# Bidirectional gated recurrence layers with normalization, followed by a feed-forward block

A Trainium2 kernel in raw Bass, and a series of changes to it. Each change is traced through the code, then its result is given.

The kernel runs eight batches through four layers of forward and backward gated scans, then through a fused projection and a feed-forward stage. A slot loop software-pipelines the jobs: TensorE does gate matmuls (`mm`) and transposes (`tokens`, `back`), ScalarE does activations, normalization and the high parts of split operands (`gates`, `norm`, `feature`), and VectorE does blends, scans, statistics and the low parts (`blend`, `scan`, `stats`, `low`). These transposes rotate through five PSUM banks, `RING`; `USERS` fixes the order of the users, `BANK` gives each its position, and `claim` waits until the user five positions earlier has been read. Every engine has its own instruction stream, and semaphores such as `s_t2`, `s_ah`, `s_al` and `s_nt` order them, with wait values taken from tables (`T2N`, `HIGHS`, `LOWS`, `NORMED`) that are meant to match the order of the calls.

## The inputs

The reference program's inputs, by name, type and shape:

~~~text
x: float32 [8, 512, 512]
ctx_1024: float32 [8, 512, 512]
cond_1024: float32 [8, 512]
L0_xcond_fusion_W: float32 [512, 1024]
L0_xcond_fusion_b: float32 [512]
L0_xcond_ln_gamma: float32 [512]
L0_xcond_ln_beta: float32 [512]
L0_ffn_W_fc: float32 [2048, 512]
L0_ffn_ln_w: float32 [2048]
L0_ffn_ln_b: float32 [2048]
L0_ffn_W_proj: float32 [512, 2048]
~~~

## The kernel

This version passes the check below. Parts that the changes do not touch are left out, as marked.

~~~python
from contextlib import ExitStack
import concourse.bass as bass
from concourse import mybir
F32 = mybir.dt.float32
F32R = mybir.dt.float32r
BF16 = mybir.dt.bfloat16
F16 = mybir.dt.float16
ALU = mybir.AluOpType
ACT = mybir.ActivationFunctionType
AX_X = mybir.AxisListType.X
RADD = bass.bass_isa.ReduceOp.add
NB = 8
S = 512
HID = 2048
L = 4
KC = 4
EPS = 1e-5
NU = 4 * NB
NC = HID // 128
NX1 = 9
LIFT = 2.0 ** 23
FALL_AT = (2, 3, 12)
LAST_ADDS = (0, 1, 2, 7)
LEFT = NB * NC - 2 - len(FALL_AT)
def behind(j):
    c = j - (NB - 1) * NC
    return None if j < 2 or c in FALL_AT else j - 2 - sum(f <= c for f in FALL_AT)
BUFFER = [j % 3 if j < (NB - 1) * NC else (j - (NB - 1) * NC + 3) % 8 for j in range(NB * NC)]
FORMER = [max([i for i in range(j) if BUFFER[i] == BUFFER[j]], default=None) for j in range(NB * NC)]
FUSE_AT = (2, 5, 8, 11)
JOBS = [
# ... lines 32 to 40 left out
NJ = len(JOBS)
JOB = {j: k for k, j in enumerate(JOBS)}
FIRST = [JOB[(b, 0, 0)] for b in range(NB)]
ORDER = [0, 1, None] + list(range(2, NJ))
SLOTS = range(6, len(ORDER) + 5)
TAILS = [(b, d, l) for b, dd, l in JOBS for d in ((0, 1) if l == 0 else (dd,))]
TAIL = {t: n for n, t in enumerate(TAILS)}
def place(t):
    return 2 * (t[0] % 2) + t[1]
def job(s):
    return ORDER[s] if 0 <= s < len(ORDER) else None
def tail(s):
    return None if job(s) is None or job(s) == NJ - 1 else TAIL[JOBS[job(s)]]
def tail_b(s):
    return TAIL[(JOBS[job(s)][0], 1, 0)] if job(s) is not None and JOBS[job(s)][2] == 0 else None
def batch(s):
    return JOBS[job(s)][0] if job(s) is not None and JOBS[job(s)][2] == 0 else None
LAST = len(TAILS) - 1
RING_SLOT = [("B", "x", -2, 2), ("B", "b", 3, 2), ("B", "f", 2, 2), ("B", "f", 2, 0), ("B", "f", 2, 1),
    ("B", "x", -1, 0), ("B", "b", 3, 3), ("B", "f", 2, 3), ("B", "b", 3, 1), ("B", "x", -1, 1), ("B", "b", 3, 0),
    ("T", "f", 1, 0), ("T", "b", 1, 0), ("T", "b", 2, 1), ("T", "f", 1, 1), ("B", "x", -2, 3)]
NORM_SLOT = [("b", 4, 0), ("f", 4, 1), ("x", -1, 0), ("f", 3, 0), ("b", 4, 1)]
FEAT_SLOT = [("b", 5, 2), ("x", 1, 0), ("f", 4, 2), ("f", 4, 0), ("f", 4, 1), ("x", 1, 3), ("b", 5, 3), ("f", 4, 3),
    ("b", 5, 1), ("b", 5, 0), ("x", 1, 1), ("x", -1, 2)]
LOW_SLOT = [("f", 4, 2), ("x", 0, 2), ("x", 1, 3), ("x", 1, 0), ("f", 4, 0), ("f", 4, 1), ("b", 5, 3), ("b", 5, 1),
    ("f", 4, 3), ("x", 1, 1), ("b", 5, 0), ("b", 4, 2)]
STAT_SLOT = [("f", 3, 0), ("b", 3, 0), ("b", 4, 1), ("f", 3, 1)]
INV_SLOT = [("f", 4, 1), ("f", 3, 0), ("b", 4, 1), ("b", 3, 0)]
START_RING = [("x", 0, 0), ("x", 0, 1), ("x", 0, 2), ("x", 0, 3), ("V", 1), ("V", 2), ("x", 1, 2), ("x", 1, 0),
    ("x", 1, 1), ("x", 1, 3), ("V", 3), ("T", 0, 0), ("T", 0, 1), ("T", 1, 1), ("T", 1, 0), ("h", 0, 0), ("h", 0, 1),
    ("W", 1), ("W", 2), ("h", 0, 2), ("h", 0, 3), ("h", 1, 3), ("h", 1, 0), ("h", 1, 2), ("h", 1, 1), ("T", 3, 1),
    ("T", 2, 1), ("T", 2, 0), ("T", 3, 0), ("G", 0), ("W", 3), ("h", 2, 1), ("h", 2, 2), ("h", 2, 0), ("h", 2, 3),
    ("h", 3, 2), ("h", 3, 3), ("h", 3, 1), ("T", 4, 0), ("h", 3, 0), ("T", 4, 1), ("h", 4, 2), ("h", 4, 0),
    ("h", 4, 1), ("h", 4, 3), ("T", 5, 0), ("T", 5, 1)]
START_NORM = [("x", 0, 0), ("x", 1, 0), ("h", 0, 0), ("h", 0, 1), ("h", 1, 1), ("h", 1, 0), ("h", 3, 1), ("h", 2, 1),
    ("h", 2, 0), ("h", 3, 0)]
START_FEAT = [("x", 0, 0), ("x", 0, 2), ("x", 0, 1), ("x", 0, 3), ("x", 1, 0), ("x", 1, 1), ("x", 1, 2), ("x", 1, 3),
    ("h", 0, 1), ("h", 0, 0), ("h", 0, 2), ("h", 0, 3), ("h", 1, 0), ("h", 1, 3), ("h", 1, 2), ("h", 1, 1),
    ("h", 2, 2), ("h", 2, 0), ("h", 2, 1), ("h", 2, 3)]
START_LOW = [("x", 0, 0), ("x", 0, 1), ("x", 0, 2), ("x", 0, 3), ("x", 1, 0), ("x", 1, 1), ("x", 1, 2), ("x", 1, 3),
    ("h", 0, 0), ("h", 0, 1), ("h", 0, 2), ("h", 0, 3), ("h", 1, 0), ("h", 1, 2), ("h", 1, 3), ("h", 1, 1),
    ("h", 2, 0), ("h", 2, 1), ("h", 2, 2), ("h", 2, 3), ("h", 3, 2)]
START_STAT = [("h", 0, 0), ("h", 0, 1), ("h", 1, 1), ("h", 1, 0), ("h", 3, 1), ("h", 2, 1), ("h", 2, 0), ("h", 3, 0)]
START_INV = [("h", 0, 0), ("h", 0, 1), ("h", 1, 1), ("h", 1, 0), ("h", 3, 1), ("h", 2, 1), ("h", 2, 0), ("h", 3, 0)]
WEIGHT_D = [(0, 1), (0, 0), (1, 0), (2, 1), (3, 1), (3, 3), (3, 2)]
WEIGHT_P = [(0, 2), (0, 3), (1, 3), (2, 0), (1, 2), (1, 1), (2, 3), (3, 0), (2, 2)]
def subject(who, s):
    return tail(s) if who == "f" else tail_b(s) if who == "b" else batch(s)
def order(first, pattern):
# ... lines 90 to 94 left out
    return out
def layer(b):
    return -1 if b[0] == "x" else TAILS[b[1]][2]
SUM_SLOT = 23
ROW_SLOT = (4, 7)
USERS = []
# ... lines 101 to 115 left out
BANK = {u: n for n, u in enumerate(USERS)}
T1N = {u: n for n, u in enumerate(u for u in USERS if u[0] == "T")}
T2N = {u: n for n, u in enumerate(u for u in USERS if u[0] in "xh")}
NBACK = len(T2N)
NORMED = {u: n + 1 for n, u in enumerate(u for u in order(START_NORM, NORM_SLOT) if 0 <= layer(u) < 3)}
HIGHS = {u: n + 1 for n, u in enumerate(u for u in order(START_FEAT, FEAT_SLOT) if layer(u) < 3)}
RESID = {u: n + 1 for n, u in enumerate(u for u in order(START_FEAT, FEAT_SLOT) if 0 <= layer(u) < 3)}
LOWS = {u: n + 1 for n, u in enumerate(u for u in order(START_LOW, LOW_SLOT) if layer(u) < 3)}
STATS = {u: n + 1 for n, u in enumerate(order(START_STAT, STAT_SLOT) + [("h", LAST, 0), ("h", LAST, 1)])}
INVS = {u: n + 1 for n, u in enumerate(order(START_INV, INV_SLOT) + [("h", LAST, 0), ("h", LAST, 1)])}
SHIFTS = {u: n + 1 for n, u in enumerate(u for u in INVS if layer(u) < 3)}
NTOK = {}
# ... lines 128 to 130 left out
NTOK_OF = list(NTOK)
ADDS = [sum(4 * (JOBS[j][2] > 0) for j in range(k + 1)) for k in range(NJ)]
BY_ROW = (1, 2, 3)
NPREP = 40
PREP0 = 16
ABS0 = 6
MADE = [2 * n if n < 8 else n + 8 for n in range(NPREP)]
def pixart_block(nc, x, wt, cond, fwt, fb, gamma, beta, fct, lnw, lnb, pjt, out):
    wfu = nc.dram_tensor("wfu_scratch", [2, 128, 8, 512], F32, kind="Internal").ap()
    wfc = nc.dram_tensor("wfc_scratch", [128, KC, 4, 512], F32, kind="Internal").ap()
    rows_hbm = nc.dram_tensor("rows_scratch", [3, 512], F32, kind="Internal").ap()
    sums_hbm = nc.dram_tensor("sums_scratch", [6, 512], F32, kind="Internal").ap()
    wpj = nc.dram_tensor("wpj_scratch", [128, NC, 512], F32, kind="Internal").ap()
    hs = nc.dram_tensor("hs_scratch", [NB, 128, 2 * KC, S], F32, kind="Internal").ap()
    ctx, p0, p1, p2, p3 = ExitStack(), ExitStack(), ExitStack(), ExitStack(), ExitStack()
    def sb(stack, name, shape, dt=F32):
        return stack.enter_context(nc.sbuf_tensor(name, shape, dt))
    def sem(name):
        return ctx.enter_context(nc.semaphore(name))
# ... lines 150 to 175 left out
    RAW = []
# ... lines 177 to 184 left out
    WH, WL = [], []
# ... lines 186 to 188 left out
    AH, AL = {}, {}
# ... lines 190 to 192 left out
    H = [sb(p1, f"H{s}", [128, KC, S]) for s in range(4)]
# ... lines 194 to 204 left out
    xh = [sb(p2, "xh0", [128, KC, S], F32R)]
    wbcol = sb(p2, "wbcol", [128, 2, NC])
    wcol, bcol = wbcol[:, 0, :], wbcol[:, 1, :]
    wb = sb(p2, "wb", [128, NC, 6], BF16)
    wrest = sb(p2, "wrest", [128, 2, NC])
    nmu = sb(p2, "nmu", [128, 2, 4])
    msum = sb(p2, "msum", [128, 2, 2, 4])
    msq = sb(p2, "msq", [128, 2, 4])
    vge = sb(p2, "vge", [128, 2, 4])
    veg = sb(p2, "veg", [128, 2, 4])
    rg = sb(p2, "rg", [128, 2, 4])
    sg = sb(p2, "sg", [128, 2, 4])
    sb(p2, "pad", [128, 336])
    x18 = sb(p2, "x18", [128, 512])
    sq = sb(p2, "sq", [128, 512])
    FUH = sb(p2, "FUH", [128, 8, 512], F32R)
    FUL = sb(p2, "FUL", [128, 8, 512], F32R)
    FCA = sb(p2, "FCA", [128, 2, 4, 512], F32R)
    PJA = sb(p2, "PJA", [128, 8, 512], F32R)
    FCB = sb(p2, "FCB", [128, 2, 4, 512], F32R)
    hc = [sb(p2, f"hc{i}", [128, 8, 128]) for i in range(2)]
    xr = [sb(p2, f"xr{i}", [128, 512]) for i in range(3)]
    n1 = sb(p2, "n1", [128, 512])
    PJB = sb(p2, "PJB", [128, 8, 512], F32R)
    hch = [sb(p2, f"hch{i}", [128, 8, 128], F32R) for i in range(2)]
# ... lines 230 to 238 left out
    acc = [sb(p2, f"acc{i}", [128, S]) for i in range(2)]
    acq = [sb(p2, f"acq{i}", [128, S]) for i in range(2)]
    cB = sb(p2, "cB", [128, 512])
    c1 = sb(p2, "c1", [128, 512])
    x1 += [sb(p2, f"x1{i}", [128, 512]) for i in range(4, 8)] + [x18]
    gh += [xh[0][:, k, :] for k in range(4)] + [hch[0][:, 0:4, :].rearrange("p a t -> p (a t)")]
    gl += [glx[:, k, :] for k in range(4)] + [hcl[0][:, 0:4, :].rearrange("p a t -> p (a t)")]
    FC = [FCA[:, k, :, :].rearrange("p c n -> p (c n)") for k in range(2)]
    FC += [FCB[:, k, :, :].rearrange("p c n -> p (c n)") for k in range(2)]
    FC16 = [FC[k].bitcast(BF16)[:, 1::2] for k in range(4)]
    PJ = [PJA[:, k, :] for k in range(8)] + [PJB[:, k, :] for k in range(8)]
    p2.close()
    PS = [ctx.enter_context(nc.psum_tensor(f"ps{i}", [128, 512], F32)) for i in range(8)]
    GATE = PS[0:3]
    RING = [PS[(7, 3, 4, 5, 6)[(i - BANK[("F", 3, 1)]) % 5]] for i in range(5)]
    TURNED, HIDDEN, PROJ = PS[0], (PS[1], PS[7]), PS[3:7]
    FUSED = {(u, h): RING[BANK[("F", u, h)] % 5] if u < 4 else PS[2] for u in range(NU) for h in range(2)}
    x_v = x.rearrange("b (i p) d -> b p i d", p=128)
    fct_v = fct.rearrange("(k p) (c n) -> p k c n", p=128, n=512)
    pjt_v = pjt.rearrange("(k p) n -> p k n", p=128)
    fwt_v = fwt.rearrange("(k p) n -> p k n", p=128)
    PIECES = [fct_v[:, k, c, :] for k in range(4) for c in range(4)] + [pjt_v[:, k, :] for k in range(16)]
    SOURCE = [fwt_v[:, k, :] for k in range(8)] + PIECES
    HOME = [wfu[i, :, k, :] for k in range(8) for i in range(2)]
    HOME += [wfc[:, k, c, :] for k in range(4) for c in range(4)] + [wpj[:, k, :] for k in range(16)]
    s_gp, s_fr = sem("s_gp"), sem("s_fr")
    s_bp, s_tot, s_mm, s_t1, s_t2 = sem("s_bp"), sem("s_tot"), sem("s_mm"), sem("s_t1"), sem("s_t2")
# ... lines 266 to 305 left out
    def stored(t):
        return 16 * (t[0] // 2 + 1)
    @block.tensor
    def _(e):
        def claim(n):
            if n < 5:
                return
            u = USERS[n - 5]
            if u[0] == "T" and layer(u) == 3:
                e.wait_ge(s_bs, 2 * STATS[("h", u[1], u[2])] - 1 + u[3])
            elif u[0] == "T":
                e.wait_ge(s_nt, 2 * NORMED[("h", u[1], u[2])] - 1 + u[3])
            elif u[0] == "F":
                e.wait_ge(f_x1, 2 * u[1] + u[2] + 1)
            elif u[0] == "G":
                e.wait_ge(s_gs, 4 * u[1] + 4)
            elif u[0] == "W":
                e.wait_ge(s_cn, 2 * u[1])
            elif u[0] == "V":
                e.wait_ge(s_rc, BY_ROW.index(u[1]) + 1)
            elif u[0] == "M":
                e.wait_ge(s_th, 2)
            else:
                e.wait_ge(s_al, LOWS[u])
        def shift(l):
            n = BANK[("W", l)]
# ... lines 332 to 344 left out
        def add_up():
            n = BANK[("M",)]
            claim(n)
            e.wait_ge(s_ss, 2)
            e.matmul(RING[n % 5][:, 0:2], ones[:].broadcast_to([128, 128]), ssum[:], start=True, stop=True).then_inc(s_tot, 1)
        def add_rows(h):
            n = BANK[("G", h)]
# ... lines 352 to 357 left out
        def mm(k, m):
            if k is None:
                return
            b, d, l = JOBS[k]
            s, i = place(JOBS[k]), 4 * k + m
            if i >= 3:
                e.wait_ge(s_sc, i - 2)
            n = 0
            for q in range(KC):
                if m == 0:
                    e.wait_ge(s_al, LOWS[("x", b, q) if l == 0 else ("h", TAIL[(b, d, l - 1)], q)])
                    if k == JOB[(0, 0, l)]:
                        if l == 0:
                            e.wait_ge(s_wa if q in (0, 3) else s_w0, (1, 1, 2, 2)[q])
                        else:
                            e.wait_ge(s_wh, 4 * l - 3 + q)
                        if (l, q) in WEIGHT_P:
                            e.wait_ge(s_wp, WEIGHT_P.index((l, q)) + 1)
                        else:
                            e.wait_ge(s_wd, WEIGHT_D.index((l, q)) + 1)
                for w, a in ((WH[l], AH[s]), (WL[l], AH[s]), (WH[l], AL[s])):
                    r = e.matmul(GATE[i % 3][:], w[:, q, m * 128:(m + 1) * 128], a[:, q, :], start=(n == 0), stop=(n == 11))
                    n += 1
            r.then_inc(s_mm, 1)
        def tokens(tau, pr):
            if tau is None:
                return
            t = TAILS[tau]
            s, k = place(t), JOB[(t[0], 0, 0)] if t[2] == 0 else JOB[t]
            if t[2] > 0:
                e.wait_ge(s_v, ADDS[k])
            elif t[1] == 0:
                e.wait_ge(s_sf, 4 * t[0] + 4)
            else:
                e.wait_ge(s_sc, 4 * k + 4)
            for i in range(2):
                n, c = BANK[("T", tau, pr, i)], (2 * pr + i) * 128
                claim(n)
                for m in range(KC):
                    r = e.transpose(RING[n % 5][:, m * 128:(m + 1) * 128], H[s][:, m, c:c + 128], ident[:])
                r.then_inc(s_t1, 1)
        def back(what, idx, m):
            if idx is None or layer((what, idx)) == 3:
                return
            n, w = BANK[(what, idx, m)], NTOK[(what, idx)] % 2
            if what == "h":
                e.wait_ge(s_nt, 2 * max(NORMED[("h", idx, 0)], NORMED[("h", idx, 1)]))
            else:
                e.wait_ge(s_xn, 4 * idx + 2)
            claim(n)
            for i in range(4):
                r = e.transpose(RING[n % 5][:, i * 128:(i + 1) * 128], ntok[w][:, i, m * 128:(m + 1) * 128], ident[:])
            r.then_inc(s_t2, 1)
        def unread(n):
            for i in range(n):
                e.transpose(GATE[2][:, 0:128], ident[:], ident[:])
        def first_back():
            for h in range(2):
# ... lines 416 to 418 left out
                for m in range(KC):
                    n = BANK[("x", 0, m)]
                    for i in (2 * h, 2 * h + 1):
                        r = e.transpose(RING[n % 5][:, i * 128:(i + 1) * 128], ntok[0][:, i, m * 128:(m + 1) * 128], ident[:])
                    if h == 1:
                        r.then_inc(s_t2, 1)
            unread(6)
        def fuse(u, h):
            e.wait_ge(f_sp, u + 1)
            if u < 4:
                claim(BANK[("F", u, h)])
            else:
                e.wait_ge(f_x1, 2 * u + h)
            if u >= 8 and u % 4 == 0 and h == 0:
                e.wait_ge(f_rd, 2 * (u // 4) - 2)
            if u == 0:
                e.wait_ge(d_fu, 32)
            if u == 4 and h == 0:
                e.wait_ge(s_sc, 4 * NJ)
                e.wait_ge(f_cs, 1)
            n = 0
            for q in range(KC * h, KC * h + KC):
                for a, w in ((hch, FUH), (hch, FUL), (hcl, FUH)):
                    r = e.matmul(FUSED[u, h][:], a[u % 2][:, q, :], w[:, q, :], start=(n == 0), stop=(n == 11))
                    n += 1
            r.then_inc(f_fu, 1)
        def feat(u):
# ... lines 446 to 449 left out
            if u >= 8 and u % 4 == 0:
                e.wait_ge(f_rd, 2 * (u // 4) - 3)
            for m in range(KC):
                r = e.transpose(TURNED[:, m * 128:(m + 1) * 128], n1[:, m * 128:(m + 1) * 128], ident[:])
# ... lines 454 to 461 left out
        def fc_three_tiles():
            e.wait_ge(f_xh, 3)
            e.wait_ge(f_xl, 3)
            e.wait_ge(d_fc, 32)
            fc_of_first(slice(0, 384))
        def fc(j):
# ... lines 468 to 471 left out
            if j == 0:
                fc_of_first(slice(384, 512)).then_inc(f_fc, 1)
                return
            if j == 1:
# ... lines 476 to 575 left out
        back("h", 2, 3)
        mm(3, 1)
        back("h", 3, 2)
        back("h", 3, 3)
        mm(3, 2)
        back("h", 3, 1)
        tokens(4, 0)
        back("h", 3, 0)
        mm(3, 3)
        tokens(4, 1)
        mm(4, 0)
        mm(4, 1)
        back("h", 4, 2)
        back("h", 4, 0)
        back("h", 4, 1)
        back("h", 4, 3)
        mm(4, 2)
        tokens(5, 0)
        tokens(5, 1)
        mm(4, 3)
        for s in SLOTS:
            if s in ROW_SLOT:
                add_rows(ROW_SLOT.index(s))
            if s == SUM_SLOT:
                add_up()
            mm(job(s), 0)
            back("x", batch(s + 2), 2)
            back("h", tail_b(s - 3), 2)
            mm(job(s), 1)
            back("h", tail(s - 2), 2)
            back("h", tail(s - 2), 0)
            back("h", tail(s - 2), 1)
            back("x", batch(s + 1), 0)
            back("h", tail_b(s - 3), 3)
            back("h", tail(s - 2), 3)
            mm(job(s), 2)
            back("h", tail_b(s - 3), 1)
            back("x", batch(s + 1), 1)
            back("h", tail_b(s - 3), 0)
            tokens(tail(s - 1), 0)
            tokens(tail_b(s - 1), 0)
            mm(job(s), 3)
            tokens(tail_b(s - 2), 1)
            tokens(tail(s - 1), 1)
            back("x", batch(s + 2), 3)
        fuse(0, 0)
        fuse(0, 1)
# ... lines 623 to 658 left out
    def _(e):
        def high_weights(k):
            e.wait_ge(d_w[0][k], 16)
            e.activation(WH[0][:, k, :], RAW[0][:, k, :], ACT.Copy).then_inc(s_wa, 1)
        def split(l, k):
            e.wait_ge(d_w[l][k], 16)
            if l == 1 and k == 0:
                e.wait_ge(d_c, 48)
            e.activation(WH[l][:, k, :], RAW[l][:, k, :], ACT.Copy, scale=gam[:, k:k + 1]).then_inc(s_wh, 1)
        def gates(k, m):
            if k is None:
                return
            b, d, l = JOBS[k]
            i = 4 * k + m
            c = i % 3
            bias = condt if l == 0 else cnd
            e.wait_ge(s_mm, i + 1)
            if i >= 5 and JOBS[(i - 5) // 4][2] == 0:
                e.wait_ge(s_sc, i - 5 + 1)
            if i >= 5 and JOBS[(i - 5) // 4][2] > 0:
                e.wait_ge(s_v, ADDS[(i - 5) // 4] - 3 + (i - 5) % 4)
            if i == 0:
                e.wait_ge(s_nc, 1)
            if m == 0 and l > 0 and k == JOB[(0, 0, l)]:
                e.wait_ge(s_cn, 2 * l)
            e.activation(yb[i % 5][:], GATE[c][:], ACT.Sigmoid, bias=ncnd[:, l, m:m + 1], scale=-1.0).then_inc(s_y, 1)
            e.activation(GATE[c][:], GATE[c][:], ACT.Tanh, bias=bias[:, l, m:m + 1]).then_inc(s_t, 1)
        def norm(tau, pr):
            if tau is None or layer(("h", tau)) == 3:
                return
            p, w = ("h", tau, pr), NTOK[("h", tau)]
            r = (STATS[p] - 1) % 8
            e.wait_ge(s_nb, SHIFTS[p])
            if w >= 2 and NORMED[p] < NORMED[("h", tau, 1 - pr)]:
                e.wait_ge(s_t2, max(T2N[(*NTOK_OF[w - 2], m)] for m in range(KC)) + 1)
            for i in range(2):
                e.activation(ntok[w % 2][:, 2 * pr + i, :], RING[BANK[("T", tau, pr, i)] % 5][:], ACT.Identity,
                             bias=nbp[:, r, i:i + 1], scale=rsp[:, r, i:i + 1]).then_inc(s_nt, 1)
        def norm_x(b):
            if b is None:
# ... lines 699 to 702 left out
            if w >= 2:
                e.wait_ge(s_t2, max(T2N[(*NTOK_OF[w - 2], m)] for m in range(KC)) + 1)
            for i in (0, 2) if b == 0 else range(4):
                if b == 0:
                    e.wait_ge(s_xb, i // 2 + 1)
                e.activation(ntok[w % 2][:, i, :], (xbuf1 if b == 1 else xbuf)[:, i, :], ACT.Identity, bias=nb[:, b % 2, i:i + 1],
                             scale=rs[:, b % 2, i:i + 1]).then_inc(s_xn, 1)
                if b == 0:
                    high_weights(3 * (i // 2))
        def feature(what, idx, m):
            if idx is None or layer((what, idx)) == 3:
                return
            u = (what, idx, m)
            n, s = BANK[u] % 5, 2 * (idx % 2) if what == "x" else place(TAILS[idx])
            e.wait_ge(s_t2, T2N[u] + 1)
            if what == "h":
                e.activation(H[s][:, m, :], RING[n][:], ACT.Identity, bias=bet[:, m:m + 1],
                             scale=gam[:, m:m + 1]).then_inc(s_h, 1)
            if what == "x" and idx >= 2:
                e.wait_ge(s_mm, 4 * JOB[(idx - 2, 0, 3)] + 4)
            e.activation(AH[s][:, m, :], RING[n][:], ACT.Copy).then_inc(s_ah, 1)
        def absolute(n):
            e.wait_ge(d_ab[n % 2], 16 * (n // 2) + 16)
            e.activation(stg2[n % 2][:], stg2[n % 2][:], ACT.Abs, accum_out=asum[:, n:n + 1]).then_inc(s_abs, 1)
        def high(n):
            r = MADE[n]
            e.wait_ge(s_ct, n + 1)
            if n == 0:
                e.wait_ge(d_row, 16 * 3)
            if r >= 3:
                e.wait_ge(d_res[r % 3], 16 * (r // 3))
            e.activation(res[r % 3][:], raw[n % 2][:], ACT.Copy).then_inc(s_ph, 1)
        def take_row(l):
            e.wait_ge(s_fr, BY_ROW.index(l) + 1)
            e.activation(bw[l], RING[BANK[("V", l)] % 5][:], ACT.Copy).then_inc(s_rc, 1)
        def sign(n):
            r = MADE[n]
            e.wait_ge(s_pl, n + 1)
            e.wait_ge(d_res[r % 3], 16 * (r // 3))
            e.activation(res[r % 3][:], stg2[n % 2][:], ACT.Sign).then_inc(s_sg, 1)
        def made(s):
            if PREP0 < s <= PREP0 + 8:
                high(s - PREP0 - 1)
            if PREP0 + 8 < s <= PREP0 + NPREP:
                sign(s - PREP0 - 1)
        def sizes(s, i):
            if ABS0 <= s < ABS0 + 16:
                absolute(2 * (s - ABS0) + i)
        def whole(u):
# ... lines 752 to 755 left out
            if u == 0:
                e.wait_ge(s_mm, 4 * JOB[(7, 0, 3)] + 4)
            e.activation(hch[i][:], hc[i][:], ACT.Copy).then_inc(f_sh, 1)
        def unit_feat(u):
            b, t = u // 4, u % 4
# ... lines 761 to 767 left out
            e.activation(xh[b % 2][:, :, t * 128:(t + 1) * 128], TURNED[:].rearrange("p (a t) -> p a t", a=KC),
                         ACT.Copy, scale=LIFT).then_inc(f_xh, 1)
        def hidden(j):
            c = j % NC
            e.wait_ge(f_fc, j + 1)
            if j >= 2:
                e.wait_ge(f_s1, j - 1)
            e.activation(g[j % 2][:], HIDDEN[j % 2][:], ACT.Gelu, scale=1.0 / LIFT).then_inc(f_g, 1)
            e.wait_ge(f_g, j + 1)
            if FORMER[j] is not None:
# ... lines 778 to 782 left out
            if j == 0:
                e.wait_ge(d_col, 32)
            e.activation(gh[BUFFER[j]][:], g[j % 2][:], ACT.Copy, scale=wcol[:, c:c + 1]).then_inc(f_hi, 1)
            if j >= 1:
                e.wait_ge(f_s2, j)
            e.activation(sq[:], g[j % 2][:], ACT.Square).then_inc(f_sq, 1)
        def evacuate(u):
# ... lines 790 to 794 left out
            if u == 0:
                e.wait_ge(f_cbo, 4)
                e.wait_ge(d_cr, 16)
            e.activation(ob[t][:], PROJ[t][:], ACT.Copy, scale=rg[:, b % 2, t:t + 1]).then_inc(f_ev, 1)
        def mean_part(u):
            e.wait_ge(f_sm, NB)
            e.wait_ge(f_s1, NB * NC)
            e.wait_ge(f_lo, NB * NC)
            e.activation(g[u % 2][:], c1[:], ACT.Copy, scale=sg[:, (NB - 1) % 2, u % 4:u % 4 + 1]).then_inc(f_mp, 1)
        for i in (1, 3):
            e.dma_start(xbuf[:, i, :], x_v[0, :, i, :]).then_inc(d_x0[i], 16)
# ... lines 806 to 858 left out
        feature("h", 2, 2)
        feature("h", 2, 0)
        feature("h", 2, 1)
        feature("h", 2, 3)
        for s in SLOTS:
            sizes(s, 0)
            norm(tail_b(s - 4), 0)
            gates(job(s - 2), 0)
            feature("h", tail_b(s - 5), 2)
            norm(tail(s - 4), 1)
            gates(job(s - 2), 1)
            feature("x", batch(s - 1), 0)
            feature("h", tail(s - 4), 2)
            feature("h", tail(s - 4), 0)
            feature("h", tail(s - 4), 1)
            feature("x", batch(s - 1), 3)
            feature("h", tail_b(s - 5), 3)
            feature("h", tail(s - 4), 3)
            feature("h", tail_b(s - 5), 1)
            feature("h", tail_b(s - 5), 0)
            gates(job(s - 2), 2)
            if s == 57:
                whole(0)
            feature("x", batch(s - 1), 1)
            sizes(s, 1)
            made(s)
            norm_x(batch(s + 1))
            norm(tail(s - 3), 0)
            gates(job(s - 2), 3)
            norm(tail_b(s - 4), 1)
# ... lines 889 to 910 left out
    def _(e):
        def blend(k, m):
            if k is None:
                return
            i = 4 * k + m
            c = i % 3
            e.wait_ge(s_t, i + 1)
            e.scalar_tensor_tensor(GATE[c][:], yb[i % 5][:], 1.0, GATE[c][:], ALU.subtract, ALU.mult, reverse0=True).then_inc(s_p, 1)
        def scan(k, m):
            if k is None:
                return
            b, d, l = JOBS[k]
            i = 4 * k + m
            c = i % 3
            e.wait_ge(s_a, i + 1)
            e.wait_ge(s_p, i + 1)
            if l > 0:
                rv = slice(None, None, -1) if d else slice(None)
                e.tensor_tensor_scan(yb[i % 5][:, rv], ab[c][:, rv], GATE[c][:, rv], 0.0, ALU.mult, ALU.add).then_inc(s_sc, 1)
                return
            s = 2 * (b % 2)
            if b >= 2 and m == 0:
                e.wait_ge(d_hs[s], stored((b - 2, 0, 3)))
                e.wait_ge(d_hs[s + 1], stored((b - 2, 1, 3)))
                e.wait_ge(s_t1, max(T1N[("T", TAIL[(b - 2, i, 3)], p, 1)] for i in (0, 1) for p in (0, 1)) + 1)
            e.tensor_tensor_scan(H[s][:, m, :], ab[c][:], GATE[c][:], 0.0, ALU.mult, ALU.add).then_inc(s_sf, 1)
            e.tensor_tensor_scan(H[s + 1][:, m, :][:, ::-1], ab[c][:, ::-1], GATE[c][:, ::-1], 0.0, ALU.mult,
                                 ALU.add).then_inc(s_sc, 1)
        def stats(tau, pr):
            if tau is None:
                return
            n = STATS[("h", tau, pr)] - 1
            r = n % 8
            for i in range(2):
                u = ("T", tau, pr, i)
                e.wait_ge(s_t1, T1N[u] + 1)
                e.bn_stats(bnp[:, r, i, 0:6], RING[BANK[u] % 5][:]).then_inc(s_bs, 1)
            for i in range(2):
                e.wait_ge(s_bs, 2 * n + i + 1)
                e.bn_aggr(mvp[:, r, i, :], bnp[:, r, i, :]).then_inc(s_ag, 1)
        def low(what, idx, m):
            if idx is None or layer((what, idx)) == 3:
                return
            u = (what, idx, m)
            s = 2 * (idx % 2) if what == "x" else place(TAILS[idx])
            e.wait_ge(s_ah, HIGHS[u])
            e.tensor_tensor(AL[s][:, m, :], RING[BANK[u] % 5][:], AH[s][:, m, :].bitcast(F32), ALU.subtract).then_inc(s_al, 1)
        def first_rows(i):
            e.wait_ge(s_xb, i // 2 + 1)
            e.tensor_scalar(ntok[0][:, i, :], xbuf[:, i, :], rs[:, 0, i:i + 1], nb[:, 0, i:i + 1], ALU.mult,
                            ALU.add).then_inc(s_xv, 1)
        def input_stats(b):
            if b is None:
                return
            r = b % 2
            if b == 0:
                e.wait_ge(s_c, 4)
                for h in range(2):
                    for i in (2 * h, 2 * h + 1):
                        e.wait_ge(d_x0[i], 16)
# ... lines 971 to 985 left out
        def high_weights(k):
            e.wait_ge(d_w[0][k], 16)
            e.tensor_copy(WH[0][:, k, :], RAW[0][:, k, :]).then_inc(s_w0, 1)
        def low_weights(l, k):
# ... lines 990 to 993 left out
            if l == 0:
                e.tensor_tensor(WL[0][:, k, :], RAW[0][:, k, :], WH[0][:, k, :].bitcast(F32), ALU.subtract).then_inc(s_wd, 1)
                return
            e.wait_ge(s_fr, BY_ROW.index(l) + 1)
            e.scalar_tensor_tensor(WL[l][:, k, :], RAW[l][:, k, :], gam[:, k:k + 1], WH[l][:, k, :].bitcast(F32), ALU.mult,
                                   ALU.subtract).then_inc(s_wd, 1)
        def biases(l):
            e.wait_ge(s_bp, l)
            e.tensor_tensor(cnd[:, l, :], RING[BANK[("W", l)] % 5][:, 0:KC], condt[:, l, :], ALU.add).then_inc(s_cn, 1)
            e.scalar_tensor_tensor(ncnd[:, l, :], RING[BANK[("W", l)] % 5][:, 0:KC], -1.0, condt[:, l, :], ALU.mult,
                                   ALU.subtract).then_inc(s_cn, 1)
        def centred(s):
            if PREP0 <= s < PREP0 + 8:
                center(s - PREP0)
        def sums_abs():
            for w in range(2):
                e.wait_ge(s_abs, 32)
                e.reduce_sum(ssum[:, w:w + 1], asum[:, 16 * w:16 * w + 16], axis=AX_X).then_inc(s_ss, 1)
        def bias_rows(h):
# ... lines 1013 to 1015 left out
            if h == 0:
                e.wait_ge(s_bp, L - 1)
            e.tensor_copy(dst, part[0:2, :]).then_inc(s_gs, 1)
            for q in range(1, KC):
                e.wait_ge(s_gs, 4 * h + q)
                e.tensor_tensor(dst, part[32 * q:32 * q + 2, :], dst, ALU.add).then_inc(s_gs, 1)
            e.wait_ge(s_gs, 4 * h + 4)
            if h == 0:
# ... lines 1024 to 1027 left out
        def center(n):
            e.wait_ge(d_raw[n % 2], 16 * (n // 2) + 16)
            e.wait_ge(d_fb, 32 if n < 4 else 48)
            e.scalar_tensor_tensor(raw[n % 2][:], raw[n % 2][:], gam[:, n % KC:n % KC + 1], fbb[:], ALU.mult,
                                   ALU.subtract).then_inc(s_ct, 1)
        def thresholds():
            e.wait_ge(s_tot, 1)
            e.tensor_scalar(th[:], RING[BANK[("M",)] % 5][:, 0:2], 1.0 / (512 * HID), 1e-6, ALU.mult, ALU.add).then_inc(s_ss, 1)
            e.wait_ge(s_ss, 3)
            e.tensor_scalar(nth[:], th[:], -0.5, None, ALU.mult).then_inc(s_th, 1)
            e.wait_ge(s_th, 1)
            e.tensor_scalar(th[:], th[:], 0.5, None, ALU.mult).then_inc(s_th, 1)
        def cut(u):
            i = u % 2
            e.wait_ge(f_sh, u + 1)
            e.tensor_tensor(hcl[i][:], hc[i][:], hch[i][:].bitcast(F32), ALU.subtract).then_inc(f_sp, 1)
        def resid(u, h):
            b, t, i, r = u // 4, u % 4, u % NX1, u % 2
# ... lines 1046 to 1068 left out
        def unit_norm(u):
            r = u % 2
            e.wait_ge(f_r1, u + 1)
            if u >= 1:
                e.wait_ge(f_t1, u)
            e.tensor_scalar(n1[:], x1[u % NX1][:], mv[:, r, 0, 0:1], rs[:, r, 0:1], ALU.subtract, ALU.mult).then_inc(f_n1, 1)
        def unit_lo(u):
            b, t = u // 4, u % 4
# ... lines 1077 to 1082 left out
            e.scalar_tensor_tensor(xl16[b % 2][:, :, sl], TURNED[:].rearrange("p (a t) -> p a t", a=KC), LIFT,
                                   xh[b % 2][:, :, sl].bitcast(F32), ALU.mult, ALU.subtract).then_inc(f_xl, 1)
        def low_part(j):
            c = j % NC
# ... lines 1087 to 1091 left out
            e.scalar_tensor_tensor(gl[BUFFER[j]][:], g[j % 2][:], wcol[:, c:c + 1], gh[BUFFER[j]][:].bitcast(F32), ALU.mult,
                                   ALU.subtract).then_inc(f_lo, 1)
        def total(j):
            b, c = j // NC, j % NC
# ... lines 1096 to 1116 left out
        def columns():
# ... lines 1118 to 1120 left out
            e.wait_ge(f_bw, 1)
            e.tensor_tensor(wrest[:], wbcol[:], piece[0], ALU.subtract).then_inc(f_bl, 1)
            e.wait_ge(f_bl, 1)
            e.tensor_copy(piece[1], wrest[:]).then_inc(f_bw, 1)
            e.wait_ge(f_bw, 2)
            e.tensor_tensor(wrest[:], wrest[:], piece[1], ALU.subtract).then_inc(f_bl, 1)
            e.wait_ge(f_bl, 2)
            e.tensor_copy(piece[2], wrest[:]).then_inc(f_bw, 1)
        def sum_rows():
            e.wait_ge(f_cc, 2)
            e.tensor_copy(ob[3][0:102, :], PS[2][0:102, :]).then_inc(f_cs, 1)
        def sum_part(q):
            if q == 1:
                e.wait_ge(f_cs, 1)
            else:
                e.wait_ge(f_cp, q - 1)
            e.tensor_tensor(ob[2][0:6, :], ob[3][32 * q:32 * q + 6, :], ob[3 if q == 1 else 2][0:6, :], ALU.add).then_inc(f_cp, 1)
        def deviation(b):
# ... lines 1139 to 1142 left out
            for i, p in enumerate((TURNED, PS[2])):
                e.wait_ge(f_st, 2 * b + 1 + i)
                e.reduce_sum(msum[:, r, i, :], p[:].rearrange("p (t n) -> p t n", t=4), axis=AX_X).then_inc(f_rd, 1)
            e.wait_ge(f_rd, 2 * b + 1)
            e.tensor_scalar(nmu[:, r, :], msum[:, r, 0, :], -1.0 / HID, None, ALU.mult).then_inc(f_mu, 1)
            e.wait_ge(f_rd, 2 * b + 2)
            e.tensor_scalar(veg[:, r, :], msum[:, r, 1, :], 1.0 / HID, EPS, ALU.mult, ALU.add).then_inc(f_vg, 1)
            e.wait_ge(f_mu, b + 1)
            e.tensor_tensor(msq[:, r, :], nmu[:, r, :], nmu[:, r, :], ALU.mult).then_inc(f_ms, 1)
            e.wait_ge(f_vg, b + 1)
            e.wait_ge(f_ms, b + 1)
            e.tensor_tensor(vge[:, r, :], veg[:, r, :], msq[:, r, :], ALU.subtract).then_inc(f_v2, 1)
        def shifted(u):
            b, t = u // 4, u % 4
            e.wait_ge(f_sm, b + 1)
            e.wait_ge(f_xc, u + 1)
            e.scalar_tensor_tensor(x1[u % NX1][:], c1[:], sg[:, b % 2, t:t + 1], x1[u % NX1][:], ALU.mult,
                                   ALU.add).then_inc(f_xb, 1)
# ... lines 1161 to 1222 left out
        low_weights(3, 3)
        low("h", 2, 0)
        low("h", 2, 1)
        scan(2, 3)
        low("h", 2, 2)
        blend(3, 0)
        low("h", 2, 3)
        scan(3, 0)
        low_weights(3, 2)
        blend(3, 1)
        low("h", 3, 2)
        for s in SLOTS:
            low("h", tail(s - 4), 2)
            low("x", batch(s), 2)
            low("x", batch(s - 1), 3)
            scan(job(s - 2), 1)
            low("x", batch(s - 1), 0)
            low("h", tail(s - 4), 0)
            low("h", tail(s - 4), 1)
            low("h", tail_b(s - 5), 3)
            stats(tail(s - 3), 0)
            low("h", tail_b(s - 5), 1)
            low("h", tail(s - 4), 3)
            stats(tail_b(s - 3), 0)
            low("x", batch(s - 1), 1)
            low("h", tail_b(s - 5), 0)
            stats(tail_b(s - 4), 1)
            blend(job(s - 2), 2)
            stats(tail(s - 3), 1)
            scan(job(s - 2), 2)
            input_stats(batch(s + 2))
            if s == ABS0 + 16:
                sums_abs()
            if s == 57:
                cut(0)
# ... lines 1258 to 1331 left out
    def _(e):
        def minus():
            e.wait_ge(d_c, 48)
            e.wait_ge(s_b32, 1)
            e.tensor_copy(bet32[:, :, 0], bet[:]).then_inc(s_b32, 1)
            e.tensor_scalar(ncnd[:, 0, :], condt[:, 0, :], -1.0, 1.0, ALU.mult, ALU.mult).then_inc(s_nc, 1)
        def keep(k, m):
# ... lines 1339 to 1344 left out
        def add(k, m):
# ... lines 1346 to 1349 left out
            e.wait_ge(s_sc, i + 1)
            e.wait_ge(s_h, RESID[("h", TAIL[(b, d, l - 1)], m)])
            e.tensor_tensor(H[s][:, m, :], H[s][:, m, :], yb[i % 5][:], ALU.add).then_inc(s_v, 1)
        def inv(tau, pr):
# ... lines 1354 to 1367 left out
        def low_weights(l, k):
# ... lines 1369 to 1374 left out
            if l > 0:
                e.wait_ge(s_fr, BY_ROW.index(l) + 1)
                e.tensor_scalar(RAW[l][:, k, :], RAW[l][:, k, :], gam[:, k:k + 1], None, ALU.mult).then_inc(s_ws, 1)
                e.wait_ge(s_ws, sum(w[0] > 0 for w in WEIGHT_P[:WEIGHT_P.index((l, k)) + 1]))
            e.tensor_tensor(WL[l][:, k, :], RAW[l][:, k, :], WH[l][:, k, :].bitcast(F32), ALU.subtract).then_inc(s_wp, 1)
        def columns_of_rows():
            e.wait_ge(d_c, 48)
            e.wait_ge(s_gb, 1)
            e.tensor_scalar(gb[:, :, 0], gam[:], 1.0 / 512, None, ALU.mult).then_inc(s_gb, 1)
            e.tensor_copy(gb[:, :, 1], bet[:]).then_inc(s_gb, 1)
# ... lines 1385 to 1414 left out
        def rest(n):
            r = MADE[n]
            e.wait_ge(s_ph, n + 1)
            if r >= 2:
                e.wait_ge(d_res[(r + 1) % 3], 16 * ((r + 1) // 3))
            e.tensor_tensor(res[(r + 1) % 3][:], raw[n % 2][:], res[r % 3][:].bitcast(F32), ALU.subtract).then_inc(s_pl, 1)
        def remains(s):
            if PREP0 < s <= PREP0 + 8:
                rest(s - PREP0 - 1)
        def pieces(s):
            if PREP0 + 8 <= s < PREP0 + NPREP:
                excess(s - PREP0)
        def addx(u):
            i = u % 3
            e.wait_ge(d_xr[i], 16 * (u // 3) + 16)
            if u == 0:
                e.wait_ge(d_fb, 64)
            e.tensor_tensor(xr[i][:], xr[i][:], fbb[:], ALU.add).then_inc(f_xf, 1)
        def inv_1(u):
            r = u % 2
            e.wait_ge(f_a1, u + 1)
            e.tensor_tensor(rs[:, r, 0:1], mv[:, r, 0:1, 1], nhalf[:, 0:1], ALU.pow).then_inc(f_r1, 1)
# ... lines 1437 to 1445 left out
        def whole_row(i):
            e.wait_ge(d_cc, 96)
            for k in (i, 2 + i):
                e.tensor_tensor((c1, cB)[i][:], (c1, cB)[i][:], ob[k][:], ALU.add).then_inc(f_cbo, 1)
                e.wait_ge(f_cbo, 2 * i + 1 + k // 2)
        def add_c(u):
            e.wait_ge(f_n1, u + 1)
            if u == 0:
                e.wait_ge(f_cbo, 4)
            e.tensor_tensor(x1[u % NX1][:], x1[u % NX1][:], cB[:], ALU.add).then_inc(f_xc, 1)
        def add_mean(u):
            e.wait_ge(f_mp, u - NU + 3)
            e.wait_ge(f_xc, u + 1)
            e.tensor_tensor(x1[u % NX1][:], x1[u % NX1][:], g[u % 2][:], ALU.add).then_inc(f_ma, 1)
        def final(u):
            e.wait_ge(f_ev, u + 1)
            e.wait_ge(f_xb, u + 1)
            e.tensor_tensor(ob[u % 4][:], ob[u % 4][:], x1[u % NX1][:], ALU.add).then_inc(f_fin, 1)
# ... lines 1464 to 1558 left out
        def load_w(l):
            v = wt[l].rearrange("(k p) n -> p k n", p=128)
            for k in range(KC):
                e.dma_start(RAW[l][:, k, :], v[:, k, :]).then_inc(d_w[l][k], 16)
        def load_x(b):
            e.wait_ge(s_xn, 2 if b == 2 else 4 * b - 2)
            if b == 2:
                e.wait_ge(s_xv, 2)
            e.dma_start(xbuf[:], x_v[b]).then_inc(d_xb, 16)
        def store(t):
            b, d, l = t
            s = place(t)
            e.wait_ge(s_v, ADDS[JOB[t]])
            e.dma_start(hs[b, :, KC * d:KC * d + KC, :], H[s][:]).then_inc(d_hs[s], 16)
# ... lines 1573 to 1714 left out
def kernel(**inputs):
# ... lines 1716 to 1736 left out
    for name, v in data.items():
        v = _np.ascontiguousarray(v)
        arrays[f"in_{name}"] = v
        args.append(nc.dram_tensor(f"in_{name}", v.shape, _mybir.dt.from_np(v.dtype), kind="ExternalInput").ap())
    o = nc.dram_tensor("out_0", (NB, S, 512), _mybir.dt.float32, kind="ExternalOutput").ap()
# ... lines 1742 to 1745 left out
~~~

## The check

Each version is built for the chip and then run in the instruction-level simulator with its race detector on. The run must end, and the outputs must be finite and agree with the reference within bounds. A version can fail by a data race (a PSUM bank conflict among them), a semaphore race, a deadlock, NaN or inf, wrong values, a read of memory that it has not written, or a refusal by the build. The simulator fills memory that was never written with NaN and refuses most reads of bytes that still belong to an earlier tile.

## Change 1, to the kernel above

~~~diff
--- before.py
+++ after.py
@@ -56,14 +56,14 @@
 def batch(s):
     return JOBS[job(s)][0] if job(s) is not None and JOBS[job(s)][2] == 0 else None
 LAST = len(TAILS) - 1
-RING_SLOT = [("B", "x", -2, 2), ("B", "b", 3, 2), ("B", "f", 2, 2), ("B", "f", 2, 0), ("B", "f", 2, 1),
-    ("B", "x", -1, 0), ("B", "b", 3, 3), ("B", "f", 2, 3), ("B", "b", 3, 1), ("B", "x", -1, 1), ("B", "b", 3, 0),
+RING_SLOT = [("B", "x", -2, 2), ("B", "b", 3, 2), ("B", "f", 2, 0), ("B", "f", 2, 1),
+    ("B", "x", -1, 0), ("B", "b", 3, 3), ("B", "f", 2, 2), ("B", "f", 2, 3), ("B", "b", 3, 1), ("B", "x", -1, 1), ("B", "b", 3, 0),
     ("T", "f", 1, 0), ("T", "b", 1, 0), ("T", "b", 2, 1), ("T", "f", 1, 1), ("B", "x", -2, 3)]
 NORM_SLOT = [("b", 4, 0), ("f", 4, 1), ("x", -1, 0), ("f", 3, 0), ("b", 4, 1)]
-FEAT_SLOT = [("b", 5, 2), ("x", 1, 0), ("f", 4, 2), ("f", 4, 0), ("f", 4, 1), ("x", 1, 3), ("b", 5, 3), ("f", 4, 3),
+FEAT_SLOT = [("b", 5, 2), ("x", 1, 0), ("f", 4, 0), ("f", 4, 1), ("x", 1, 3), ("b", 5, 3), ("f", 4, 2), ("f", 4, 3),
     ("b", 5, 1), ("b", 5, 0), ("x", 1, 1), ("x", -1, 2)]
-LOW_SLOT = [("f", 4, 2), ("x", 0, 2), ("x", 1, 3), ("x", 1, 0), ("f", 4, 0), ("f", 4, 1), ("b", 5, 3), ("b", 5, 1),
-    ("f", 4, 3), ("x", 1, 1), ("b", 5, 0), ("b", 4, 2)]
+LOW_SLOT = [("x", 0, 2), ("x", 1, 3), ("x", 1, 0), ("f", 4, 0), ("f", 4, 1), ("b", 5, 3), ("b", 5, 1),
+    ("f", 4, 2), ("f", 4, 3), ("x", 1, 1), ("b", 5, 0), ("b", 4, 2)]
 STAT_SLOT = [("f", 3, 0), ("b", 3, 0), ("b", 4, 1), ("f", 3, 1)]
 INV_SLOT = [("f", 4, 1), ("f", 3, 0), ("b", 4, 1), ("b", 3, 0)]
 START_RING = [("x", 0, 0), ("x", 0, 1), ("x", 0, 2), ("x", 0, 3), ("V", 1), ("V", 2), ("x", 1, 2), ("x", 1, 0),
@@ -248,9 +248,14 @@
     FC16 = [FC[k].bitcast(BF16)[:, 1::2] for k in range(4)]
     PJ = [PJA[:, k, :] for k in range(8)] + [PJB[:, k, :] for k in range(8)]
     p2.close()
-    PS = [ctx.enter_context(nc.psum_tensor(f"ps{i}", [128, 512], F32)) for i in range(8)]
+    ps = ctx.enter_context(nc.psum_tensor("ps", [128, 8, 512], F32))
+    PS = [ps[:, i, :] for i in range(8)]
     GATE = PS[0:3]
-    RING = [PS[(7, 3, 4, 5, 6)[(i - BANK[("F", 3, 1)]) % 5]] for i in range(5)]
+    RING_PS = [(7, 3, 4, 5, 6)[(i - BANK[("F", 3, 1)]) % 5] for i in range(5)]
+    RING = [PS[i] for i in RING_PS]
+    def two_banks(n):
+        i = RING_PS[n % 5]
+        return ps[:, 7:2:-4, :] if i == 7 else ps[:, i:i + 2, :]
     TURNED, HIDDEN, PROJ = PS[0], (PS[1], PS[7]), PS[3:7]
     FUSED = {(u, h): RING[BANK[("F", u, h)] % 5] if u < 4 else PS[2] for u in range(NU) for h in range(2)}
     x_v = x.rearrange("b (i p) d -> b p i d", p=128)
@@ -602,11 +607,11 @@
             back("x", batch(s + 2), 2)
             back("h", tail_b(s - 3), 2)
             mm(job(s), 1)
-            back("h", tail(s - 2), 2)
             back("h", tail(s - 2), 0)
             back("h", tail(s - 2), 1)
             back("x", batch(s + 1), 0)
             back("h", tail_b(s - 3), 3)
+            back("h", tail(s - 2), 2)
             back("h", tail(s - 2), 3)
             mm(job(s), 2)
             back("h", tail_b(s - 3), 1)
@@ -721,6 +726,15 @@
             if what == "x" and idx >= 2:
                 e.wait_ge(s_mm, 4 * JOB[(idx - 2, 0, 3)] + 4)
             e.activation(AH[s][:, m, :], RING[n][:], ACT.Copy).then_inc(s_ah, 1)
+        def feature_pair(idx, p):
+            if idx is None or layer(("h", idx)) == 3:
+                return
+            n, s = BANK[("h", idx, 2 * p)], place(TAILS[idx])
+            for m in (2 * p, 2 * p + 1):
+                e.wait_ge(s_t2, T2N[("h", idx, m)] + 1)
+                e.activation(H[s][:, m, :], RING[BANK[("h", idx, m)] % 5][:], ACT.Identity, bias=bet[:, m:m + 1],
+                             scale=gam[:, m:m + 1]).then_inc(s_h, 1)
+            e.activation(AH[s][:, 2 * p:2 * p + 2, :], two_banks(n), ACT.Copy).then_inc(s_ah, 2)
         def absolute(n):
             e.wait_ge(d_ab[n % 2], 16 * (n // 2) + 16)
             e.activation(stg2[n % 2][:], stg2[n % 2][:], ACT.Abs, accum_out=asum[:, n:n + 1]).then_inc(s_abs, 1)
@@ -868,12 +882,10 @@
             norm(tail(s - 4), 1)
             gates(job(s - 2), 1)
             feature("x", batch(s - 1), 0)
-            feature("h", tail(s - 4), 2)
-            feature("h", tail(s - 4), 0)
-            feature("h", tail(s - 4), 1)
+            feature_pair(tail(s - 4), 0)
             feature("x", batch(s - 1), 3)
             feature("h", tail_b(s - 5), 3)
-            feature("h", tail(s - 4), 3)
+            feature_pair(tail(s - 4), 1)
             feature("h", tail_b(s - 5), 1)
             feature("h", tail_b(s - 5), 0)
             gates(job(s - 2), 2)
@@ -955,6 +967,13 @@
             s = 2 * (idx % 2) if what == "x" else place(TAILS[idx])
             e.wait_ge(s_ah, HIGHS[u])
             e.tensor_tensor(AL[s][:, m, :], RING[BANK[u] % 5][:], AH[s][:, m, :].bitcast(F32), ALU.subtract).then_inc(s_al, 1)
+        def low_pair(idx, p):
+            if idx is None or layer(("h", idx)) == 3:
+                return
+            s, m = place(TAILS[idx]), slice(2 * p, 2 * p + 2)
+            e.wait_ge(s_ah, HIGHS[("h", idx, 2 * p + 1)])
+            e.tensor_tensor(AL[s][:, m, :], two_banks(BANK[("h", idx, 2 * p)]), AH[s][:, m, :].bitcast(F32),
+                            ALU.subtract).then_inc(s_al, 2)
         def first_rows(i):
             e.wait_ge(s_xb, i // 2 + 1)
             e.tensor_scalar(ntok[0][:, i, :], xbuf[:, i, :], rs[:, 0, i:i + 1], nb[:, 0, i:i + 1], ALU.mult,
@@ -1232,17 +1251,15 @@
         blend(3, 1)
         low("h", 3, 2)
         for s in SLOTS:
-            low("h", tail(s - 4), 2)
             low("x", batch(s), 2)
             low("x", batch(s - 1), 3)
             scan(job(s - 2), 1)
             low("x", batch(s - 1), 0)
-            low("h", tail(s - 4), 0)
-            low("h", tail(s - 4), 1)
+            low_pair(tail(s - 4), 0)
             low("h", tail_b(s - 5), 3)
             stats(tail(s - 3), 0)
             low("h", tail_b(s - 5), 1)
-            low("h", tail(s - 4), 3)
+            low_pair(tail(s - 4), 1)
             stats(tail_b(s - 3), 0)
             low("x", batch(s - 1), 1)
             low("h", tail_b(s - 5), 0)
~~~

The change puts all PSUM banks in one tensor `ps` and, in the slot loop, handles tail features two at a time with `feature_pair` and `low_pair`, reordering the backs to suit. Two things are to be checked: whether every pair, including those that `START_RING` places, lies in the two banks that `two_banks` names, and whether no `stats` wait depends on a bank that a later `low_pair` frees.

`START_RING` lists tail 4 as `("h", 4, 2), ("h", 4, 0), ("h", 4, 1), ("h", 4, 3)`, and the start code calls `back` in that order: ring positions n to n+3. `two_banks` returns the bank of the position given and the next ring bank. `START_FEAT` ends at tail 2, so tail 4 goes through `feature_pair`. Pair 0 starts at n+1 and is right; pair 1 starts at n, so its `ACT.Copy` reads the banks of m = 2 and m = 0.

VectorE's `low_pair(tail(s - 4), 0)` waits for the `s_ah` count that pair 0 raises, then reads the bank at n+1. ScalarE's pair 1 waits only on `s_t2` and reads that bank too. Nothing orders the two reads, and the Trainium skill's PSUM page counts two engines reading one bank as a collision. This is a data race.

The second half of `("T", 5, 0)` sits at n+5, so its `claim` waits for `LOWS[("h", 4, 2)]`. `low_pair(tail(s - 4), 1)` signals that behind `stats(tail(s - 3), 0)`, which waits for this transpose: a deadlock. VectorE reaches the racing read before that `stats`.

Verdict: it fails with a data race.

Result: the version failed with a data race.

~~~text
PsumBankConflict: PSUM bank conflict (core 0): DVE READ(ps) and the earlier Activation READ(ps) both use PSUM bank 7, partitions 0-31, and nothing orders them: the earlier instruction is Activation instruction #130 and engine DVE is only synchronized with Activation instructions through #127. Two engines may not access one 2048-byte PSUM bank within the same 32-partition quadrant at the same time, reads included and whether or not their bytes overlap (here partitions 0-127 on Activation and 0-127 on DVE): the bank is one single-ported RAM per partition and the hardware does not arbitrate. On trn2 the NEFF runs to completion and NRT reports TRAINIUM_NC_ERROR_TYPE_PSUM_COLLISION (NRT_EXEC_COMPLETED_WITH_ERR, code 1004), a colliding read can return corrupted data and a colliding Activation or DVE write is mostly dropped; measured for every pairing of a PE write, an Activation read or write and a DVE read or write in one block, clean across quadrants and across banks. Order the two with a semaphore wait, or put them on different banks. (neuron-cc's scheduler fences such pairs, in a pass concourse does not run; Tile serializes the accesses to each PSUM bank.)
[cut]
~~~

## Change 2, to the kernel above

This one passes the check and is taken as given; a later change starts from it.

~~~diff
--- before.py
+++ after.py
@@ -248,9 +248,13 @@
     FC16 = [FC[k].bitcast(BF16)[:, 1::2] for k in range(4)]
     PJ = [PJA[:, k, :] for k in range(8)] + [PJB[:, k, :] for k in range(8)]
     p2.close()
-    PS = [ctx.enter_context(nc.psum_tensor(f"ps{i}", [128, 512], F32)) for i in range(8)]
+    ps = ctx.enter_context(nc.psum_tensor("ps", [128, 8, 512], F32))
+    PS = [ps[:, i, :] for i in range(8)]
     GATE = PS[0:3]
-    RING = [PS[(7, 3, 4, 5, 6)[(i - BANK[("F", 3, 1)]) % 5]] for i in range(5)]
+    RING_PS = [(7, 3, 4, 5, 6)[(i - BANK[("F", 3, 1)]) % 5] for i in range(5)]
+    RING = [PS[i] for i in RING_PS]
+    def two_banks(n):
+        return ps[:, RING_PS[n % 5]:RING_PS[n % 5] + 2, :]
     TURNED, HIDDEN, PROJ = PS[0], (PS[1], PS[7]), PS[3:7]
     FUSED = {(u, h): RING[BANK[("F", u, h)] % 5] if u < 4 else PS[2] for u in range(NU) for h in range(2)}
     x_v = x.rearrange("b (i p) d -> b p i d", p=128)
~~~

## Change 3, to the kernel above

~~~diff
--- before.py
+++ after.py
@@ -70,8 +70,8 @@
     ("x", 1, 1), ("x", 1, 3), ("V", 3), ("T", 0, 0), ("T", 0, 1), ("T", 1, 1), ("T", 1, 0), ("h", 0, 0), ("h", 0, 1),
     ("W", 1), ("W", 2), ("h", 0, 2), ("h", 0, 3), ("h", 1, 3), ("h", 1, 0), ("h", 1, 2), ("h", 1, 1), ("T", 3, 1),
     ("T", 2, 1), ("T", 2, 0), ("T", 3, 0), ("G", 0), ("W", 3), ("h", 2, 1), ("h", 2, 2), ("h", 2, 0), ("h", 2, 3),
-    ("h", 3, 2), ("h", 3, 3), ("h", 3, 1), ("T", 4, 0), ("h", 3, 0), ("T", 4, 1), ("h", 4, 2), ("h", 4, 0),
-    ("h", 4, 1), ("h", 4, 3), ("T", 5, 0), ("T", 5, 1)]
+    ("h", 3, 2), ("h", 3, 3), ("h", 3, 1), ("T", 4, 0), ("h", 3, 0), ("T", 4, 1), ("h", 4, 0), ("h", 4, 1),
+    ("h", 4, 2), ("h", 4, 3), ("T", 5, 0), ("T", 5, 1)]
 START_NORM = [("x", 0, 0), ("x", 1, 0), ("h", 0, 0), ("h", 0, 1), ("h", 1, 1), ("h", 1, 0), ("h", 3, 1), ("h", 2, 1),
     ("h", 2, 0), ("h", 3, 0)]
 START_FEAT = [("x", 0, 0), ("x", 0, 2), ("x", 0, 1), ("x", 0, 3), ("x", 1, 0), ("x", 1, 1), ("x", 1, 2), ("x", 1, 3),
~~~

The change lists the four backs of tail 4 in `START_RING` in the order 0, 1, 2, 3 and leaves the engines' calls as they are. Two things are to be checked: whether each `feature("h", 4, m)` reads its bank only after its own `back` has written it, given the new `T2N`, and whether each `claim` can be met and waits for the bank's previous reader.

The four backs now hold positions n to n+3 and `T2N` values t to t+3 for m = 0, 1, 2, 3. TensorE still calls m = 2, 0, 1, 3, so `s_t2` reaches t+1, t+2, t+3, t+4 in that order. ScalarE calls `feature("h", tail(s - 4), 2)` first, and its wait is t+3: backs 2, 0 and 1 are complete, because the Trainium skill's TensorE page has matmuls complete in program order. Features 0 and 1 follow that wait, and feature 3 waits for t+4. Each reads a written bank.

Positions n-5 to n-1 hold the halves of `("T", 4, 0)`, then `("h", 3, 0)`, then the halves of `("T", 4, 1)`. Backs 0, 1 and 3 claim transposes of tail 4, whose norms `back` itself awaits on `s_nt`. Back 2 claims n+2 and awaits `LOWS[("h", 3, 0)]`. VectorE issues that low in slot 6 ahead of `scan` (3, 2), which `mm(4, 1)` already awaited as `s_sc` 15.

Positions n+5 to n+7, transposes of tail 5, await lows 0, 1 and 2, all issued before `stats(tail(s - 3), 0)`. Every claim is met.

Verdict: it passes the check.

Result: the version passed the check.

## Change 4, on top of change 2

~~~diff
--- before.py
+++ after.py
@@ -56,22 +56,22 @@
 def batch(s):
     return JOBS[job(s)][0] if job(s) is not None and JOBS[job(s)][2] == 0 else None
 LAST = len(TAILS) - 1
-RING_SLOT = [("B", "x", -2, 2), ("B", "b", 3, 2), ("B", "f", 2, 2), ("B", "f", 2, 0), ("B", "f", 2, 1),
-    ("B", "x", -1, 0), ("B", "b", 3, 3), ("B", "f", 2, 3), ("B", "b", 3, 1), ("B", "x", -1, 1), ("B", "b", 3, 0),
+RING_SLOT = [("B", "x", -2, 2), ("B", "b", 3, 2), ("B", "f", 2, 0), ("B", "f", 2, 1),
+    ("B", "x", -1, 0), ("B", "b", 3, 3), ("B", "f", 2, 2), ("B", "f", 2, 3), ("B", "b", 3, 1), ("B", "x", -1, 1), ("B", "b", 3, 0),
     ("T", "f", 1, 0), ("T", "b", 1, 0), ("T", "b", 2, 1), ("T", "f", 1, 1), ("B", "x", -2, 3)]
 NORM_SLOT = [("b", 4, 0), ("f", 4, 1), ("x", -1, 0), ("f", 3, 0), ("b", 4, 1)]
-FEAT_SLOT = [("b", 5, 2), ("x", 1, 0), ("f", 4, 2), ("f", 4, 0), ("f", 4, 1), ("x", 1, 3), ("b", 5, 3), ("f", 4, 3),
+FEAT_SLOT = [("b", 5, 2), ("x", 1, 0), ("f", 4, 0), ("f", 4, 1), ("x", 1, 3), ("b", 5, 3), ("f", 4, 2), ("f", 4, 3),
     ("b", 5, 1), ("b", 5, 0), ("x", 1, 1), ("x", -1, 2)]
-LOW_SLOT = [("f", 4, 2), ("x", 0, 2), ("x", 1, 3), ("x", 1, 0), ("f", 4, 0), ("f", 4, 1), ("b", 5, 3), ("b", 5, 1),
-    ("f", 4, 3), ("x", 1, 1), ("b", 5, 0), ("b", 4, 2)]
+LOW_SLOT = [("x", 0, 2), ("x", 1, 3), ("x", 1, 0), ("f", 4, 0), ("f", 4, 1), ("b", 5, 3), ("f", 4, 2), ("f", 4, 3),
+    ("b", 5, 1), ("x", 1, 1), ("b", 5, 0), ("b", 4, 2)]
 STAT_SLOT = [("f", 3, 0), ("b", 3, 0), ("b", 4, 1), ("f", 3, 1)]
 INV_SLOT = [("f", 4, 1), ("f", 3, 0), ("b", 4, 1), ("b", 3, 0)]
 START_RING = [("x", 0, 0), ("x", 0, 1), ("x", 0, 2), ("x", 0, 3), ("V", 1), ("V", 2), ("x", 1, 2), ("x", 1, 0),
     ("x", 1, 1), ("x", 1, 3), ("V", 3), ("T", 0, 0), ("T", 0, 1), ("T", 1, 1), ("T", 1, 0), ("h", 0, 0), ("h", 0, 1),
     ("W", 1), ("W", 2), ("h", 0, 2), ("h", 0, 3), ("h", 1, 3), ("h", 1, 0), ("h", 1, 2), ("h", 1, 1), ("T", 3, 1),
     ("T", 2, 1), ("T", 2, 0), ("T", 3, 0), ("G", 0), ("W", 3), ("h", 2, 1), ("h", 2, 2), ("h", 2, 0), ("h", 2, 3),
-    ("h", 3, 2), ("h", 3, 3), ("h", 3, 1), ("T", 4, 0), ("h", 3, 0), ("T", 4, 1), ("h", 4, 2), ("h", 4, 0),
-    ("h", 4, 1), ("h", 4, 3), ("T", 5, 0), ("T", 5, 1)]
+    ("h", 3, 2), ("h", 3, 3), ("h", 3, 1), ("T", 4, 0), ("h", 3, 0), ("T", 4, 1), ("h", 4, 0), ("h", 4, 1),
+    ("h", 4, 2), ("h", 4, 3), ("T", 5, 0), ("T", 5, 1)]
 START_NORM = [("x", 0, 0), ("x", 1, 0), ("h", 0, 0), ("h", 0, 1), ("h", 1, 1), ("h", 1, 0), ("h", 3, 1), ("h", 2, 1),
     ("h", 2, 0), ("h", 3, 0)]
 START_FEAT = [("x", 0, 0), ("x", 0, 2), ("x", 0, 1), ("x", 0, 3), ("x", 1, 0), ("x", 1, 1), ("x", 1, 2), ("x", 1, 3),
@@ -589,9 +589,9 @@
         tokens(4, 1)
         mm(4, 0)
         mm(4, 1)
-        back("h", 4, 2)
         back("h", 4, 0)
         back("h", 4, 1)
+        back("h", 4, 2)
         back("h", 4, 3)
         mm(4, 2)
         tokens(5, 0)
@@ -606,11 +606,11 @@
             back("x", batch(s + 2), 2)
             back("h", tail_b(s - 3), 2)
             mm(job(s), 1)
-            back("h", tail(s - 2), 2)
             back("h", tail(s - 2), 0)
             back("h", tail(s - 2), 1)
             back("x", batch(s + 1), 0)
             back("h", tail_b(s - 3), 3)
+            back("h", tail(s - 2), 2)
             back("h", tail(s - 2), 3)
             mm(job(s), 2)
             back("h", tail_b(s - 3), 1)
@@ -725,6 +725,19 @@
             if what == "x" and idx >= 2:
                 e.wait_ge(s_mm, 4 * JOB[(idx - 2, 0, 3)] + 4)
             e.activation(AH[s][:, m, :], RING[n][:], ACT.Copy).then_inc(s_ah, 1)
+        def feature_pair(idx, p):
+            if idx is None or layer(("h", idx)) == 3:
+                return
+            n, s = BANK[("h", idx, 2 * p)], place(TAILS[idx])
+            for m in (2 * p, 2 * p + 1):
+                e.wait_ge(s_t2, T2N[("h", idx, m)] + 1)
+                e.activation(H[s][:, m, :], RING[BANK[("h", idx, m)] % 5][:], ACT.Identity, bias=bet[:, m:m + 1],
+                             scale=gam[:, m:m + 1]).then_inc(s_h, 1)
+            if RING_PS[n % 5] < 7:
+                e.activation(AH[s][:, 2 * p:2 * p + 2, :], two_banks(n), ACT.Copy).then_inc(s_ah, 2)
+                return
+            for m in (2 * p, 2 * p + 1):
+                e.activation(AH[s][:, m, :], RING[BANK[("h", idx, m)] % 5][:], ACT.Copy).then_inc(s_ah, 1)
         def absolute(n):
             e.wait_ge(d_ab[n % 2], 16 * (n // 2) + 16)
             e.activation(stg2[n % 2][:], stg2[n % 2][:], ACT.Abs, accum_out=asum[:, n:n + 1]).then_inc(s_abs, 1)
@@ -872,12 +885,10 @@
             norm(tail(s - 4), 1)
             gates(job(s - 2), 1)
             feature("x", batch(s - 1), 0)
-            feature("h", tail(s - 4), 2)
-            feature("h", tail(s - 4), 0)
-            feature("h", tail(s - 4), 1)
+            feature_pair(tail(s - 4), 0)
             feature("x", batch(s - 1), 3)
             feature("h", tail_b(s - 5), 3)
-            feature("h", tail(s - 4), 3)
+            feature_pair(tail(s - 4), 1)
             feature("h", tail_b(s - 5), 1)
             feature("h", tail_b(s - 5), 0)
             gates(job(s - 2), 2)
@@ -959,6 +970,16 @@
             s = 2 * (idx % 2) if what == "x" else place(TAILS[idx])
             e.wait_ge(s_ah, HIGHS[u])
             e.tensor_tensor(AL[s][:, m, :], RING[BANK[u] % 5][:], AH[s][:, m, :].bitcast(F32), ALU.subtract).then_inc(s_al, 1)
+        def low_pair(idx, p):
+            if idx is None or layer(("h", idx)) == 3:
+                return
+            n, s, m = BANK[("h", idx, 2 * p)], place(TAILS[idx]), slice(2 * p, 2 * p + 2)
+            if RING_PS[n % 5] == 7:
+                low("h", idx, 2 * p)
+                low("h", idx, 2 * p + 1)
+                return
+            e.wait_ge(s_ah, HIGHS[("h", idx, 2 * p + 1)])
+            e.tensor_tensor(AL[s][:, m, :], two_banks(n), AH[s][:, m, :].bitcast(F32), ALU.subtract).then_inc(s_al, 2)
         def first_rows(i):
             e.wait_ge(s_xb, i // 2 + 1)
             e.tensor_scalar(ntok[0][:, i, :], xbuf[:, i, :], rs[:, 0, i:i + 1], nb[:, 0, i:i + 1], ALU.mult,
@@ -1236,17 +1257,15 @@
         blend(3, 1)
         low("h", 3, 2)
         for s in SLOTS:
-            low("h", tail(s - 4), 2)
             low("x", batch(s), 2)
             low("x", batch(s - 1), 3)
             scan(job(s - 2), 1)
             low("x", batch(s - 1), 0)
-            low("h", tail(s - 4), 0)
-            low("h", tail(s - 4), 1)
+            low_pair(tail(s - 4), 0)
             low("h", tail_b(s - 5), 3)
+            low_pair(tail(s - 4), 1)
             stats(tail(s - 3), 0)
             low("h", tail_b(s - 5), 1)
-            low("h", tail(s - 4), 3)
             stats(tail_b(s - 3), 0)
             low("x", batch(s - 1), 1)
             low("h", tail_b(s - 5), 0)
~~~

The change pairs tail features through `feature_pair` and `low_pair`, reorders the start-up and slot backs and tables, and puts the second `low_pair` ahead of `stats(tail(s - 3), 0)`. Two things are to be checked: whether every pair sent to `two_banks` occupies consecutive banks from the first slot on, and whether the engines' orders match the tables, so that each `s_ah` and `s_al` wait is met.

`START_RING` and the start code both give tail 4 the order 0, 1, 2, 3. In the slots, TensorE's calls follow `RING_SLOT`: 0 and 1 adjacent, then, after `("B", "b", 3, 3)`, 2 and 3 adjacent. Each pair holds positions n and n+1. Along 7, 3, 4, 5, 6 the bank after 3, 4, 5 or 6 is the next number, and a first bank of 7 goes bank by bank. `two_banks` therefore names the pair's own banks.

ScalarE's order is that of `FEAT_SLOT`, a pair adding 2 to `s_ah` for its two entries. VectorE's is that of `LOW_SLOT`: pair 0, `("b", 5, 3)`, pair 1, `("b", 5, 1)`. `low_pair` awaits the second member's `HIGHS`. Bank by bank, both `ACT.Identity` reads precede both copies, so each `low` finds ScalarE finished with its bank.

In a slot with only an `f` tail, the second half of `T` 0 claims m = 0's bank. With a `b` tail the order `f` 2, `f` 3, `b` 1, `b` 0, `T` puts it five after m = 2. Both low pairs, and the lows of `x` 2, `b` 2 and `b` 3 that the halves of `T` 0 may claim instead, precede `stats(tail(s - 3), 0)`, so each claim is met.

Verdict: it passes the check.

Result: the version passed the check.
